# A change to a kernel

A Trainium2 kernel in raw Bass. Each change is traced through the code before it is run; then its result is given, and at the end why.

## The inputs

The reference program's inputs, by name, type and shape:

~~~text
L0_attn_x: float32 [2, 1024, 128]
L0_attn_Wq: float32 [4, 128, 128]
L0_attn_bq: float32 [4, 128]
L0_attn_Wk: float32 [4, 128, 128]
L0_attn_bk: float32 [4, 128]
L0_attn_Wv: float32 [4, 128, 128]
L0_attn_bv: float32 [4, 128]
L0_attn_Wo: float32 [4, 128, 128]
L0_attn_bo: float32 [4, 128]
L0_attn_u_bias: float32 [4, 16, 8]
L0_attn_W1: float32 [4, 512, 128]
L0_attn_b1: float32 [4, 512]
L0_attn_W2: float32 [4, 128, 512]
L0_attn_b2: float32 [4, 128]
L0_attn_ln1_w: float32 [4, 128]
L0_attn_ln1_b: float32 [4, 128]
L0_attn_ln2_w: float32 [4, 128]
L0_attn_ln2_b: float32 [4, 128]
L0_ffn_W: float32 [128, 128]
L0_ffn_b: float32 [128]
L0_ffn_lora_down: float32 [4, 100]
L0_ffn_lora_up: float32 [50, 4]
L0_ffn_down_aux: float32 [100, 128]
L0_ffn_up_aux: float32 [128, 50]
L1_attn_wq: float32 [16, 64, 128]
L1_attn_wk: float32 [16, 64, 128]
L1_attn_wv: float32 [16, 64, 128]
L1_attn_wo: float32 [128, 1024]
L1_ffn_gate_w: float32 [8, 128]
L1_ffn_wg: float32 [8, 128, 176]
L1_ffn_wu: float32 [8, 128, 176]
L1_ffn_wd: float32 [8, 176, 128]
L1_ffn_swg: float32 [128, 352]
L1_ffn_swu: float32 [128, 352]
L1_ffn_swd: float32 [352, 128]
~~~

## The kernel

This version passes the check below. Parts that the changes do not touch are left out, as marked.

~~~python
from contextlib import ExitStack
import numpy as np
import concourse.bass as bass
from concourse import mybir
F32 = mybir.dt.float32
BF16 = mybir.dt.bfloat16
ALU = mybir.AluOpType
ACT = mybir.ActivationFunctionType
AX_X = mybir.AxisListType.X
P = 128
NB, S, D = 2, 1024, 128
T = NB * S
NT = T // P
CH = 512
NC = T // CH
TPC = CH // P
LAYERS, H0, HD0, FF = 4, 16, 8, 512
NTB, CB = NT // NB, NC // NB
GH = 4
NG = NB * H0 // GH
GPB = NG // NB
NF = FF // P
TERMS = [(0, 0), (0, 1), (0, 2), (1, 0), (1, 1), (2, 0)]
HALF = len(TERMS) * HD0
KROWS = 2 * HALF
KMAX = KROWS + 2
SB_ = S // P
SCALE0 = HD0 ** -0.5
NEG = -1.0e30
H1, HD1 = 16, 64
KFULL = 96
SCALE1 = HD1 ** -0.5
NE, INTER, SHARED = 8, 176, 352
HID = NE * INTER + SHARED
NHC = -(-HID // P)
LORA_R, LORA_D, LORA_U = 4, 100, 50
WQ, WQS, WK, WV, WO = range(5)
VC = ["bq", "bqs", "u", "us", "bk", "ln1w", "ln1b", "ln2w", "ln2b", "b1_0", "b1_1", "b1_2", "b1_3"]
COL = {n: i for i, n in enumerate(VC)}
NVC = len(VC)
VB = {"bv": 0, "bo": 1, "b2": 2}
SB_ = S // P
STEPS = [(c, jb, max(c * CH, jb * P), (c + 1) * CH - max(c * CH, jb * P))
         for c in range(S // CH) for jb in range((c + 1) * TPC)]
NS = len(STEPS)
DIAG = [jb * P >= c * CH for c, jb, _, _ in STEPS]
C_END = [max(s for s in range(NS) if STEPS[s][0] == c) for c in range(S // CH)]
ATILES = [(ib, k0, min((ib + 1) * P - k0, CH), (ib + 1) * P - k0 <= CH)
          for ib in range(SB_) for k0 in range(0, (ib + 1) * P, CH)]
LAG = 2
SLOTS = NS + LAG
A_LIST = [(r, *a) for a in ATILES for r in range(GH)]
NA = len(A_LIST)
A_SLOTS = [5, 5, 5, 7, 5, 5, 5, 4, 4, 3]
A_FROM = [sum(A_SLOTS[:i]) for i in range(len(A_SLOTS) + 1)]
T_SLOT = [C_END[0] + LAG + 2, SLOTS - 1]
M_SLOT = len(A_SLOTS) - 1
assert A_FROM[-1] == NA
NEXT_SLOT = {("X", 0): 1, ("X", 1): 2, ("O", 0): 3, ("O", 1): 4, ("L", 0): 9, ("L", 1): 10}
def group_items(last):
    out = []
    for slot in range(SLOTS):
        if not last:
            if slot < len(A_SLOTS):
                out += [(slot, "A", i) for i in range(A_FROM[slot], A_FROM[slot + 1])]
            if slot == M_SLOT:
                out.append((slot, "M", 0))
        if last:
            out += [(slot, *x) for x, at_slot in NEXT_SLOT.items() if at_slot == slot]
        out += [(slot, "T", c) for c in range(S // CH) if T_SLOT[c] == slot]
    return out
V_LN, V_PROJ, V_A = NC, 3 * NC, NA + 1
V_GROUP = V_A + S // CH
V_ATT = V_A + (NG - 1) * V_GROUP + len(group_items(True))
V_LAYER = V_LN + V_PROJ + V_ATT + 4 * NC - len(NEXT_SLOT)
V_START = 2 * NC + 3
LN_AT = [b * 3 * CB + x for b in range(NB) for x in range(CB)]
Q_AT = [b * 3 * CB + CB + 2 * x for b in range(NB) for x in range(CB)]
V_G0 = V_LN + V_PROJ + V_A
V_POST = V_LN + V_PROJ + V_ATT
A_K, A_B, A_G = NC // 2, NS * GH // 2, 2 * NF
A_LAYER = A_K + NG * A_B + A_G
USES = [len(range(u, NG, 3)) for u in range(3)]
# ... lines 84 to 86 left out
LAG_T, LAG_V = 2, 3
V_TILES = CH // HD1
V1_PROJ = NC + NT // V_TILES
P_SLOT = LAG_V
HALVES = S // CH
POST1 = {("X", 0): 7, ("Y", 0): 8, ("X", HALVES): 9, ("Y", HALVES): 10, ("X", 1): 11, ("Y", 1): 12,
         ("X", HALVES + 1): 15, ("Y", HALVES + 1): 16}
X_BUF = {0: 0, HALVES: 1, 1: 0, HALVES + 1: 1}
def blocks1(n):
    return [(b, kb, (i * TPC + kb) * P) for i, (b, ib) in enumerate(STEPS1[n]) for kb in range(ib + 1)]
# ... lines 97 to 100 left out
            def step(lag):
                n = slot - lag
                return None if n >= NS1 or (n < 0 and first and not u) else (u - (n < 0), n % NS1)
# ... lines 104 to 117 left out
def vec_only(items):
    return [x for x in items if x[0] != "S"]
def place(first, last, kind, u, which):
    own, before = vec_only(pair_items(first, last)), vec_only(pair_items(False, False))
    if (kind, u, which) in own:
        return own.index((kind, u, which))
    return before.index((kind, u + 2, which)) - len(before)
V_R = V_START + LAYERS * V_LAYER
V_MOE = V_R + NC + 1 + NC
MOE_J = 2 * NC
MOE_TURNS = NHC // 2
assert NE + 1 <= 32 and KFULL == 3 * 32
MOE_V = 2 * MOE_J
V_H = V_MOE + MOE_TURNS * MOE_V
V_P0 = V_H + V1_PROJ
V_P1 = V_P0 + len(vec_only(pair_items(True, False)))
V_PAIR = len(vec_only(pair_items(False, False)))
A_MOE = LAYERS * A_LAYER
A_H = A_MOE + MOE_TURNS * MOE_J
# ... lines 137 to 139 left out
def at(items, kind, which):
    return [i for i, (_, k, w) in enumerate(items) if (k, w) == (kind, which)][0]
def m_item(g):
    return V_G0 - 1 if g == 0 else V_G0 + (g - 1) * V_GROUP + at(group_items(False), "M", 0)
def t_item(g, c):
    return V_G0 + g * V_GROUP + at(group_items(g == NG - 1), "T", c)
LN_LAST = "last"
def post_at(kind, c):
    if kind == "W":
        return V_POST + 3 * (NC - CB) + c
    if c < CB:
        return V_G0 + (NG - 1) * V_GROUP + at(group_items(True), kind, c)
    return V_POST + "XOL".index(kind) * (NC - CB) + c - CB
N_ROUTE = 31
def down_at(j):
    return 2 * j + 2 if j < MOE_J - 1 else 2 * MOE_J - 1
def up_at(j):
    return max(2 * j - 1, 0)
def build(nc, x_d, wa_d, w1_d, w2_d, vc_d, vb_d, wt_d, fb_d, ld_d, da_d, lu_d, ua_d, rot_d, pos_d,
          qkv1_d, wo1_d, gate_d, moe_d, out_d):
    q_scr = nc.dram_tensor("q_scr", [NB, H0, KROWS, S], BF16, kind="Internal").ap()
    k_scr = nc.dram_tensor("k_scr", [NB, H0, HALF, S], BF16, kind="Internal").ap()
    p_scr = nc.dram_tensor("p_scr", [3, HD0, S], BF16, kind="Internal").ap()
    with ExitStack() as ctx:
        def sb(name, shape, dt=F32):
            return ctx.enter_context(nc.sbuf_tensor(name, shape, dt))
        def sem(name):
            return ctx.enter_context(nc.semaphore(name))
        vecb = [ctx.enter_context(nc.psum_tensor(f"vecb{i}", [P, CH], F32)) for i in range(2)]
        actb = [ctx.enter_context(nc.psum_tensor(f"actb{i}", [P, 2, CH], F32)) for i in range(2)]
        ctxb = ctx.enter_context(nc.psum_tensor("ctxb", [P, 2, CH], F32))
# ... lines 171 to 208 left out
        wtf = sb("wtf", [P, NT, 3, 32])
        ownb = sb("ownb", [KFULL, 2, P], BF16)
        hid = big[:, :].rearrange("p (m t) -> p m t", m=NF)
        rtmp, kf = hid[:, 2, :], hid[:, 3, :]
        qf = xn[:, :, :].rearrange("p t d -> p (t d)")
        rf = att[:, :, :].rearrange("p t d -> p (t d)")
# ... lines 215 to 219 left out
        mw = vst[:, :, :, :, :].rearrange("p u a b c -> p (u a b c)")[:, 0:2 * 4 * P].rearrange("p (u d) -> p u d", u=2)
        wT = kst[0:KFULL, 2, 0:T // S, :].rearrange("p u t -> p (u t)")
        moeb = pbuf[:, 0:6 * CH].rearrange("p (x u t) -> p x u t", x=3, u=2)
        prob1 = pbuf[:, 0:BUF1 * S].rearrange("p (u t) -> p u t", u=BUF1)
# ... lines 224 to 229 left out
        def s(name):
            if name not in names:
                names[name] = sem(name)
            return names[name]
        def vec_read(idx):
            return idx + 3
        act_read = vec_read
        def ln_count(n, b):
            return NB * 2 * LAYERS + 3 + b if n is LN_LAST else NB * n + b
        def alone(eng, name):
            eng.sem_inc(s(name), 1)
        block = ctx.enter_context(nc.Block())
        UNITS = [(b, w) for b in range(NB) for w in ("k", "q", "r")]
        NU, NW = len(UNITS), len(UNITS) // NB
        SCR = 3 * len(TERMS)
# ... lines 245 to 257 left out
        POS_DMAS = 1 + len(TERMS)
        @block.sync
        def _(sp):
            def load(dst, src, name):
                sp.dma_start(dst, src).then_inc(s(name), 16)
# ... lines 263 to 281 left out
            def stack_load(g):
                u, (b, hg) = g % 3, divmod(g, GPB)
                hs = slice(hg * GH, (hg + 1) * GH)
                load(qst[0:KROWS, u], q_scr[b, hs].rearrange("h r t -> r h t"), f"stack_in{u}")
                load(kst[HALF:KROWS, u], k_scr[b, hs].rearrange("h r t -> r h t"), f"stack_in{u}")
# ... lines 287 to 289 left out
            def next_weights(l):
                sp.wait_ge(s("vec_full"), V_START + l * V_LAYER + post_at("O", NC - 1) + 1)
                load(wa[:, :, :], wa_d[l + 1], "weights_in")
                sp.wait_ge(s("bias_added"), 2 * l + 2)
                load(vb[:, :, :], vb_d[l + 1], "weights_in")
                sp.wait_ge(s("act_read"), act_read((l + 1) * A_LAYER - 1))
                load(vc[:, :], vc_d[l + 1], "weights_in")
                load(w1[:, :], w1_d[l + 1], "weights_in")
                sp.wait_ge(s("vec_full"), V_START + (l + 1) * V_LAYER)
                load(w2[:, :, :], w2_d[l + 1], "w2_in")
            def layer(l, last):
                for n, (b, w) in enumerate(UNITS):
                    col = slice(b * S, (b + 1) * S)
                    if n == NW:
                        sp.wait_ge(s("scr_out0"), 16 * SCR * (l + 1))
                        for g in range(2):
                            stack_load(g)
                        sp.wait_ge(s("vec_read"), vec_read(V_START + l * V_LAYER + V_LN + 2 * NC - 1))
                        stack_load(2)
                    for part in range(3):
                        if part < 2:
                            sp.wait_ge(s(("part1", "part2")[part]), l * NU + n + 1)
                        else:
                            sp.wait_ge(s(f"part3_{b}"), l * NW + n % NW + 1)
                        for t, (qpart, kpart) in enumerate(TERMS):
                            if (kpart if w == "k" else qpart) == part:
                                row = t * HD0 + (HALF if w == "q" else 0)
                                load((k_scr if w == "k" else q_scr)[b, :, row:row + HD0, :],
                                     parts[w][:, part, col], f"scr_out{b}")
                for g in range(NG):
                    sp.wait_ge(s("vec_read"), vec_read(V_START + l * V_LAYER + m_item(g)))
                    for k in range(2):
                        load(qst[KROWS + k:KROWS + k + 1, g % 3].rearrange("p h (i t) -> p (h i) t", t=P),
                             nm[:, k, :], "maxrow_in")
                    if 1 <= g and g + 2 < NG:
                        sp.wait_ge(s("act_full"), l * A_LAYER + A_K + g * A_B)
                        if g + 2 == GPB:
                            sp.wait_ge(s("scr_out1"), 16 * SCR * (l + 1))
                        stack_load(g + 2)
                if not last:
                    next_weights(l)
            with sp.Fori(0, LAYERS - 1) as l:
                layer(l, False)
            layer(LAYERS - 1, True)
            sp.wait_ge(s("vec_read"), vec_read(V_R - 1))
            load(vc[:, 0:NE], gate_d, "gate_in")
            for u in range(2):
                load(mw[:, u, :], moe_d[u], f"moe_in{u}")
            with sp.Fori(1, MOE_TURNS) as i:
                for u in range(2):
                    sp.wait_ge(s("vec_full"), V_MOE + (i - 1) * MOE_V + down_at((u + 1) * NC - 1) + 1)
                    load(mw[:, u, :], moe_d[i * 2 + u], f"moe_in{u}")
            def head_weights(hd, par):
                load(w1[:, par * 3 * HD1:(par + 1) * 3 * HD1], qkv1_d[hd], f"head_in{par}")
            def pair_weights(j, base, first, last):
                for u in range(2):
                    if not last:
                        sp.wait_ge(s("vec_full"), V_P0 if first and not u else
                                   base + place(first, last, "P", u - 1, V1_PROJ - 1) + 1)
                        head_weights(2 * j + u + 2, u)
                    if not u:
                        if not first:
                            sp.wait_ge(s("vec_full"), base + place(first, last, "Y", -1, HALVES + 1) + 1)
                        load(wa[:, 0, :], wo1_d[j], "wo_in")
            for u in range(2):
                head_weights(u, u)
            pair_weights(0, V_P0, True, False)
            with sp.Fori(1, H1 // 2 - 1) as j:
                pair_weights(j, V_P1 + (j - 1) * V_PAIR, False, False)
            pair_weights(H1 // 2 - 1, V_P1 + (H1 // 2 - 2) * V_PAIR, False, True)
            sp.wait_ge(s("vec_read"), vec_read(V_P1 + (H1 // 2 - 2) * V_PAIR
                                               + len(vec_only(pair_items(False, True))) - 1))
            load(out_d.rearrange(tok, p=P), res[:, :, :], "out_done")
            sp.wait_ge(s("out_done"), 16)
        @block.gpsimd
        def _(pool):
            pool.memset(ident[:, :], 0.0).then_inc(s("pool_zero"), 1)
            pool.memset(amask[:, :], 0.0).then_inc(s("pool_zero"), 1)
            pool.memset(vst[:, :, :, :, :], 0.0).then_inc(s("pool_zero"), 1)
            pool.memset(half[:, :], -0.5).then_inc(s("half_set"), 1)
            pool.memset(identb[:, :], 0.0).then_inc(s("pool_zero"), 1)
            pool.memset(bmask[:, :], 0.0).then_inc(s("pool_zero"), 1)
            pool.wait_ge(s("pool_zero"), 5)
            pool.affine_select(out=identb[:, :], in_=identb[:, :], compare_op=ALU.not_equal, fill=1.0, base=0,
                               pattern=[[-1, P]], channel_multiplier=1).then_inc(s("ident_set"), 1)
            pool.affine_select(out=bmask[:, :], in_=bmask[:, :], compare_op=ALU.is_ge, fill=NEG, base=0,
                               pattern=[[1, P]], channel_multiplier=-1).then_inc(s("ident_set"), 1)
            pool.affine_select(out=ident[:, :], in_=ident[:, :], compare_op=ALU.not_equal, fill=1.0, base=0,
                               pattern=[[-1, P]], channel_multiplier=1).then_inc(s("ident_set"), 1)
            pool.affine_select(out=amask[:, CH - P:CH], in_=amask[:, CH - P:CH], compare_op=ALU.is_ge, fill=NEG,
                               base=0, pattern=[[-1, P]], channel_multiplier=1).then_inc(s("amask_set"), 1)
            pool.memset(vst[:, :, :, :, HD0:HD0 + 1].rearrange("p u a h o -> p (u a h) o"), 1.0)\
                .then_inc(s("ones_set"), 1)
            pool.wait_ge(s("half_set"), 1)
            def ln_rstd(n, b, eps):
                k, tiles = ln_count(n, b), slice(b * NTB, (b + 1) * NTB)
                pool.wait_ge(s("ln_aggr"), NTB * (k + 1))
                alone(pool, "pool_seen")
                pool.tensor_scalar(vare[:, tiles], mv[:, tiles, 1], eps, None, ALU.add).then_inc(s("ln_eps"), 1)
                pool.wait_ge(s("ln_eps"), k + 1)
                pool.tensor_tensor(rstd[:, tiles], vare[:, tiles], half[:, tiles], ALU.pow)\
                    .then_inc(s("ln_rstd"), 1)
            for b in range(NB):
                ln_rstd(0, b, 1e-5)
            ln_rstd(1, 0, 1e-6)
            pool.wait_ge(s("pos_part1"), 1)
            pool.tensor_tensor(kf[0:HD0, 0:S], kf[0:HD0, 0:S], kp[0:HD0, 0, 0:S],
                               ALU.subtract).then_inc(s("pos_remainder"), 1)
            pool.wait_ge(s("pos_part2"), 1)
            pool.tensor_tensor(kp[0:HD0, 2, 0:S], kf[0:HD0, 0:S], kp[0:HD0, 1, 0:S],
                               ALU.subtract).then_inc(s("pos_part3"), 1)
            pool.memset(kst[KROWS:KMAX, :, :, :].rearrange("p u h t -> p (u h t)"), 1.0).then_inc(s("ones_set"), 1)
            pool.wait_ge(s("ones_set"), 2)
            with pool.Fori(0, LAYERS) as l:
                ln_rstd(1 + 2 * l, 1, 1e-6)
                split(pool, l, 1)
                def add_row(which, n_ln):
                    pool.wait_ge(s("ln_xn"), NT * (n_ln + 1))
                    row = vb[:, which:which + 1, :].to_broadcast([P, NT, D])
                    pool.tensor_tensor(h[:, :, :], h[:, :, :], row, ALU.add).then_inc(s("bias_added"), 1)
                def stage_v(g):
                    b, hg = divmod(g, GPB)
                    pool.wait_ge(s("prob_read"), 3 + (l * NG + max(g - 1, 0)) * NS)
                    alone(pool, "pool_seen")
                    src = vtok[:, b * SB_:(b + 1) * SB_, hg * GH * HD0:(hg + 1) * GH * HD0]
                    pool.tensor_copy(vst[:, g % 2, :, :, 0:HD0],
                                     src.rearrange("p t (h d) -> p t h d", h=GH)).then_inc(s("vst_ready"), 1)
                pool.wait_ge(s("vec_read"), vec_read(V_START + l * V_LAYER + V_LN + V_PROJ - 1))
                for g in range(2):
                    stage_v(g)
                pool.wait_ge(s("weights_in"), 64 * (l + 1))
                add_row(VB["bo"], 1 + 2 * l)
                for g in range(2, NG):
                    stage_v(g)
                for b in range(NB):
                    ln_rstd(2 + 2 * l, b, 1e-6)
                add_row(VB["b2"], 2 + 2 * l)
                ln_rstd(3 + 2 * l, 0, 1e-6)
            for b in range(NB):
                ln_rstd(LN_LAST, b, 1e-5)
            with pool.Fori(0, MOE_TURNS) as i:
                for u in range(2):
                    pool.wait_ge(s(f"moe_in{u}"), 16 * (i + 1))
                    pool.wait_ge(s("act_full"), A_MOE + i * MOE_J - (1 - u) * NC)
                    alone(pool, "pool_seen")
                    pool.tensor_copy(ownb[:, u, :], mw[0:KFULL, u, 3 * P:4 * P]).then_inc(s("owner_ready"), 1)
        @block.scalar
        def _(act):
            act.sem_inc(s("act_read"), 2)
            act.sem_inc(s("ctx_read"), 2)
            act.wait_ge(s("pos_in"), 16)
            act.activation(kp[0:HD0, 0, 0:S], kf[0:HD0, 0:S], ACT.Copy).then_inc(s("pos_part1"), 1)
            act.wait_ge(s("pos_remainder"), 1)
            act.activation(kp[0:HD0, 1, 0:S], kf[0:HD0, 0:S], ACT.Copy).then_inc(s("pos_part2"), 1)
            act.wait_ge(s("pos_out"), 16)
            with act.Fori(0, LAYERS) as l:
                base = l * A_LAYER
                vbase = V_START + l * V_LAYER
                act.wait_ge(s("weights_in"), 64 * (l + 1))
                def first_part(b, w):
                    col = slice(b * S, (b + 1) * S)
                    if w == "k":
                        act.wait_ge(s("act_full"), base + b + 1)
                        act.activation(kf[:, col], actb[b % 2][:, :, :].rearrange("p a t -> p (a t)"),
                                       ACT.Identity, bias=vc[:, COL["bk"]:COL["bk"] + 1])\
                            .then_inc(s("act_read"), 1)
                        act.wait_ge(s("act_read"), act_read(base + b))
                    else:
                        act.wait_ge(s("vec_read"), vec_read(vbase + Q_AT[(b + 1) * CB - 1] + 1))
                    act.activation(parts[w][:, 0, col], whole[w][:, col], ACT.Copy).then_inc(s("part1"), 1)
                def second_part(n):
                    b, w = UNITS[n]
                    col = slice(b * S, (b + 1) * S)
                    act.wait_ge(s(f"remainder{b}"), l * NW + n % NW + 1)
                    act.activation(parts[w][:, 1, col], whole[w][:, col], ACT.Copy).then_inc(s("part2"), 1)
                for n in range(NU):
                    first_part(*UNITS[n])
                    if n % NW:
                        second_part(n - 1)
                    if n % NW == NW - 1:
                        second_part(n)
                act.wait_ge(s("scr_out1"), 16 * SCR * (l + 1))
                for g in range(NG):
                    def evacuate(c):
                        act.wait_ge(s("prob_read"), 3 + (l * NG + g) * NS + C_END[c] + 1)
                        if g:
                            act.wait_ge(s("vec_full"), vbase + t_item(g - 1, c) + 1)
                        act.activation(osb[:, c, :], ctxb[:, c, :], ACT.Copy).then_inc(s("ctx_read"), 1)
                    for st, (c, jb, i0, w) in enumerate(STEPS):
                        act.wait_ge(s("prob_read"), (l * NG + g) * NS + st + 1)
                        for pr in range(GH // 2):
                            k = A_K + g * A_B + st * (GH // 2) + pr
                            act.wait_ge(s("act_full"), base + k + 1)
                            act.activation(prob[:, (g * NS + st) % 3, 2 * pr:2 * pr + 2, 0:w],
                                           actb[k % 2][:, :, 0:w], ACT.Exp, scale=SCALE0).then_inc(s("act_read"), 1)
                        if st == C_END[0] + LAG:
                            evacuate(0)
                    evacuate(1)
                for n in range(A_G):
                    cp, m = divmod(n, NF)
                    k = A_K + NG * A_B + n
                    act.wait_ge(s("act_full"), base + k + 1)
                    act.activation(hid[:, m, cp * 2 * CH:(cp + 1) * 2 * CH],
                                   actb[k % 2][:, :, :].rearrange("p a t -> p (a t)"), ACT.Gelu,
                                   bias=vc[:, COL["b1_0"] + m:COL["b1_0"] + m + 1]).then_inc(s("act_read"), 1)
            act.wait_ge(s("route"), 3)
            act.activation(wr[:, 1], wr[:, 1], ACT.Exp).then_inc(s("route_exp"), 1)
            with act.Fori(0, MOE_TURNS) as i:
                for j in range(MOE_J):
                    act.wait_ge(s("act_full"), A_MOE + i * MOE_J + j + 1)
                    act.activation(moeb[:, 0, j % 2, :], actb[j % 2][:, 0, :], ACT.Silu).then_inc(s("silu"), 1)
                    act.activation(moeb[:, 1, j % 2, :], actb[j % 2][:, 1, :], ACT.Copy).then_inc(s("act_read"), 1)
            def pair_exp(j, base, first, last):
                for kind, u, n in pair_items(first, last):
                    if kind != "S":
                        continue
                    k = (2 * j + u) * NS1 + n
                    act.wait_ge(s("max1_ready"), k + 1)
                    if n >= BUF1 or u or not first:
                        un, m = u - (n < BUF1), (n - BUF1) % NS1
                        x = -(-len(blocks1(m)) // TPC) - 1
                        act.wait_ge(s("vec_full"), base + place(first, last, "T", un, (m, x)) + 1)
                    if u or not first:
                        act.wait_ge(s("vec_read"), vec_read(base + place(first, last, "V", u - 1, n)))
                    src, dst = pairs[n % BUF1][:, :, :].rearrange("p u t -> p (u t)"), prob1[:, n % BUF1, :]
                    for i, (b, ib) in enumerate(STEPS1[n]):
                        col = slice(i * CH, i * CH + (ib + 1) * P)
                        ins = act.activation(dst[:, col], src[:, col], ACT.Exp, bias=nmax[:, n, i:i + 1],
                                             accum_out=zsum[:, n, i:i + 1])
                    ins.then_inc(s("act_read"), 1)
            pair_exp(0, V_P0, True, False)
            with act.Fori(1, H1 // 2 - 1) as j:
                pair_exp(j, V_P1 + (j - 1) * V_PAIR, False, False)
            pair_exp(H1 // 2 - 1, V_P1 + (H1 // 2 - 2) * V_PAIR, False, True)
        @block.tensor
        def _(pe):
            pe.sem_inc(s("prob_read"), 3)
            pe.wait_ge(s("ident_set"), 3)
            def vec_bank(idx, par):
                pe.wait_ge(s("vec_read"), idx + 1)
                return vecb[par % 2]
            def transposes(idx, par, src, c, n_ln):
                pe.wait_ge(s("ln_xn"), NTB * ln_count(n_ln, 0) + TPC * (c + 1))
                bank = vec_bank(idx, par)
                for j in range(TPC):
                    mm = pe.transpose(bank[:, j * P:(j + 1) * P], src[:, c * TPC + j, :], ident[:, :])
                mm.then_inc(s("vec_full"), 1)
            def add_mask(scores):
                return pe.matmul(scores, identb[:, :], bmask[:, :], start=False, stop=True)
            for c in range(NC):
                transposes(c, c, h, c, 0)
            pe.wait_ge(s("lora_in"), 96)
            k = NC
            bank = vec_bank(k, k)
            pe.matmul(bank[0:LORA_R, 0:D], lws[0:LORA_D, 0:LORA_R], lw[0:LORA_D, 0, :], start=True,
                      stop=True).then_inc(s("vec_full"), 1)
            bank = vec_bank(k + 1, k + 1)
            pe.wait_ge(s("vec_read"), vec_read(k))
            pe.matmul(bank[0:LORA_U, 0:D], lws[0:LORA_R, LORA_R:LORA_R + LORA_U], lw[0:LORA_R, 1, :], start=True,
                      stop=True).then_inc(s("vec_full"), 1)
            bank = vec_bank(k + 2, k + 2)
            pe.wait_ge(s("vec_read"), vec_read(k + 1))
            pe.matmul(bank[:, 0:D], lw[0:LORA_U, 2, :], lws[0:LORA_U, LORA_R + LORA_U:], start=True,
                      stop=True).then_inc(s("vec_full"), 1)
            pe.wait_ge(s("vec_read"), vec_read(k + 2))
            for c in range(NC):
                idx = k + 3 + c
                bank = vec_bank(idx, idx)
                for j in range(TPC):
                    t = c * TPC + j
                    mm = pe.matmul(bank[:, j * P:(j + 1) * P], xnT[:, t * P:(t + 1) * P], lw[:, 0, :],
                                   start=True, stop=True)
                mm.then_inc(s("vec_full"), 1)
            with pe.Fori(0, LAYERS) as l:
                vbase = V_START + l * V_LAYER
                abase = l * A_LAYER
                def vbank(k):
                    return vec_bank(vbase + k, V_START + k)
                def dense(k, w, c):
                    bank = vbank(k)
                    pe.matmul(bank[:, :], w, xnT[:, c * CH:(c + 1) * CH], start=True,
                              stop=True).then_inc(s("vec_full"), 1)
# ... lines 572 to 592 left out
                def pass_a(g, k, i):
                    r, ib, k0, w, _ = A_LIST[i]
                    if i == 0:
                        pe.wait_ge(s(f"stack_in{g % 3}"), 32 * (l * USES[g % 3] + g // 3 + 1))
                    bank = vbank(k)
                    pe.matmul(bank[:, 0:w], qst[0:KROWS, g % 3, r, ib * P:(ib + 1) * P],
                              kst[0:KROWS, g % 3, r, k0:k0 + w], start=True, stop=True).then_inc(s("vec_full"), 1)
                def maxima(g, k):
                    bank = vbank(k)
                    pe.wait_ge(s("max_ready"), l * NG + g + 1)
                    pe.transpose(bank[0:GH * SB_, 0:P], mxa[:, :, :].rearrange("p h i -> p (h i)"),
                                 ident[:, :]).then_inc(s("vec_full"), 1)
# ... lines 605 to 617 left out
                def pv(g, st):
                    c, jb, i0, w = STEPS[st]
                    if st == 0:
                        pe.wait_ge(s("vst_ready"), l * NG + g + 1)
                    if jb == 0:
                        pe.wait_ge(s("ctx_read"), (l * NG + g) * (S // CH) + c + 1)
                    pe.wait_ge(s("act_read"), act_read(abase + A_K + g * A_B + 2 * st + 1))
                    for r in range(GH):
                        mm = pe.matmul(ctxb[32 * r:32 * r + 32, c, i0 - c * CH:CH], vst[:, g % 2, jb, r, :],
                                       prob[:, (g * NS + st) % 3, r, 0:w], start=(jb == 0), stop=(st == C_END[c]))
                    mm.then_inc(s("prob_read"), 1)
                def turn(g, k, c):
                    bank = vbank(k)
                    pe.wait_ge(s("ctx_read"), 2 + (l * NG + g) * (S // CH) + c + 1)
                    for j in range(TPC):
                        mm = pe.transpose(bank[:, j * P:(j + 1) * P], osb[:, c, j * P:(j + 1) * P], ident[:, :])
                    mm.then_inc(s("vec_full"), 1)
# ... lines 635 to 639 left out
                def contexts(c):
                    bank = vbank(post_at("X", c))
                    pe.wait_ge(s("vec_read"), vec_read(vbase + t_item((c // CB + 1) * GPB - 1, c % CB)))
                    for j in range(TPC):
                        mm = pe.transpose(bank[:, j * P:(j + 1) * P], att[:, c * TPC + j, :], ident[:, :])
                    mm.then_inc(s("vec_full"), 1)
                def project_out(c):
                    bank = vbank(post_at("O", c))
                    pe.wait_ge(s("vec_read"), vec_read(vbase + post_at("X", c)))
                    for j in range(TPC):
                        t = c * TPC + j
                        mm = pe.matmul(bank[:, j * P:(j + 1) * P], xnT[:, t * P:(t + 1) * P], wa[:, WO, :],
                                       start=True, stop=True)
                    mm.then_inc(s("vec_full"), 1)
                def second_norm(c):
                    k = post_at("L", c)
                    transposes(vbase + k, V_START + k, xn, c, 2 + 2 * l)
# ... lines 657 to 703 left out
                for c in range(NC):
# ... lines 705 to 708 left out
                    for j in range(TPC):
                        t = c * TPC + j
                        for m in range(NF):
                            mm = pe.matmul(bank[:, j * P:(j + 1) * P], hid[:, m, t * P:(t + 1) * P], w2[:, m, :],
                                           start=(m == 0), stop=(m == NF - 1))
                    mm.then_inc(s("vec_full"), 1)
            for c in range(NC):
                transposes(V_R + c, V_R + c, xn, c, LN_LAST)
            pe.wait_ge(s("vec_read"), vec_read(V_R + NC - 1))
            pe.wait_ge(s("gate_in"), 16)
# ... lines 719 to 724 left out
            for c in range(NC):
                idx = V_R + NC + 1 + c
                bank = vec_bank(idx, idx)
                for j in range(TPC):
                    mm = pe.transpose(bank[0:KFULL, j * P:(j + 1) * P],
                                      wtf[:, c * TPC + j, :, :].rearrange("p k e -> p (k e)"), ident[:, :])
                mm.then_inc(s("vec_full"), 1)
            pe.wait_ge(s("vec_read"), vec_read(V_MOE - 1))
            with pe.Fori(0, MOE_TURNS) as i:
                def down(j):
                    u, c = divmod(j, NC)
                    k = down_at(j)
                    bank = vec_bank(V_MOE + i * MOE_V + k, V_MOE + k)
                    pe.wait_ge(s("vec_read"), vec_read(V_MOE + i * MOE_V + up_at(j)))
                    for x in range(TPC):
                        mm = pe.matmul(bank[:, x * P:(x + 1) * P], moeb[:, 2, j % 2, x * P:(x + 1) * P],
                                       mw[:, u, 2 * P:3 * P], start=True, stop=True)
                    mm.then_inc(s("vec_full"), 1)
# ... lines 743 to 760 left out
            def project(idx, par_v, par, turn, n):
                wt = w1[:, par * 3 * HD1:(par + 1) * 3 * HD1]
                if n == 0:
                    pe.wait_ge(s(f"head_in{par}"), 16 * (turn + 1))
                bank = vec_bank(idx, par_v)
                if n < NC:
                    mm = pe.matmul(bank[:, :], wt[:, 0:2 * HD1], xnT[:, n * CH:(n + 1) * CH], start=True, stop=True)
                else:
                    for j in range(V_TILES):
                        t = (n - NC) * V_TILES + j
                        mm = pe.matmul(bank[:, j * HD1:(j + 1) * HD1], xnT[:, t * P:(t + 1) * P],
                                       wt[:, 2 * HD1:3 * HD1], start=True, stop=True)
                mm.then_inc(s("vec_full"), 1)
            def scores1(k, par, n):
                pe.wait_ge(s("act_read"), A_H + k + 3 - BUF1)
                pair = pairs[n % BUF1][:, :, :].rearrange("p u t -> p (u t)")
                for i, (b, ib) in enumerate(STEPS1[n]):
                    q = hid[0:KFULL, 2 * par, b * S + ib * P:b * S + (ib + 1) * P]
                    for k0 in range(0, (ib + 1) * P, CH):
                        k1 = min(k0 + CH, (ib + 1) * P)
                        mm = pe.matmul(pair[:, i * CH + k0:i * CH + k1], q,
                                       hid[0:KFULL, 2 * par + 1, b * S + k0:b * S + k1],
                                       start=True, stop=k1 <= ib * P)
                    mm = pe.matmul(pair[:, i * CH + ib * P:i * CH + (ib + 1) * P], bmask[:, :], identb[:, :],
                                   start=False, stop=True)
                mm.then_inc(s("act_full"), 1)
            pe.wait_ge(s("zeros1_set"), 1)
            pe.wait_ge(s("ctx_read"), CX0)
            pe.wait_ge(s("act_read"), A_H + 2)
            for n in range(V1_PROJ):
                project(V_H + n, V_H + n, 0, 0, n)
            def pair(j, base, pbase, first, last):
                v = 0
                for kind, u, x in pair_items(first, last):
# ... lines 795 to 810 left out
                    if kind == "V":
                        m = -(-len(blocks1(x)) // TPC) - 1
                        pe.wait_ge(s("vec_read"), vec_read(base + place(first, last, "T", u, (x, m))))
                        for i, (b, kb, _) in enumerate(blocks1(x)):
                            slot = [y for y, (bb, _) in enumerate(STEPS1[x]) if bb == b][0]
                            mm = pe.matmul(bank[:, slot * HD1:(slot + 1) * HD1], probT[:, x % BUF1, i * P:(i + 1) * P],
                                           vh[par][:, b * SB_ + kb, 0:HD1], start=(kb == 0),
                                           stop=(kb == STEPS1[x][slot][1]))
                        mm.then_inc(s("vec_full"), 1)
# ... lines 820 to 839 left out
        def _(dve):
            dve.sem_inc(s("vec_read"), 2)
            def full(idx):
                dve.wait_ge(s("vec_full"), idx + 1)
            def own(idx):
                dve.wait_ge(s("vec_read"), idx + 2)
            def ln_stats(n, b, src):
                k, tiles = ln_count(n, b), range(b * NTB, (b + 1) * NTB)
                if not isinstance(n, int) or n or b:
                    dve.wait_ge(s("ln_xn"), NTB * (k - b))
                for t in tiles:
                    dve.bn_stats(stats[:, t, :], src[:, t, :]).then_inc(s("ln_stat"), 1)
                dve.wait_ge(s("ln_stat"), NTB * (k + 1))
                alone(dve, "dve_seen")
                for t in tiles:
                    dve.bn_aggr(mv[:, t, :], stats[:, t, :]).then_inc(s("ln_aggr"), 1)
            def ln_apply(n, b, src, dst):
                dve.wait_ge(s("ln_rstd"), ln_count(n, b) + 1)
                for t in range(b * NTB, (b + 1) * NTB):
                    dve.tensor_scalar(dst[:, t, :], src[:, t, :], mv[:, t, 0:1], rstd[:, t:t + 1],
                                      ALU.subtract, ALU.mult).then_inc(s("ln_xn"), 1)
# ... lines 861 to 889 left out
            def row_max(bank, out, w, diagonal):
                if diagonal:
                    alone(dve, "dve_seen")
                    return dve.tensor_tensor_reduce(bank[:, 0:w], bank[:, 0:w], amask[:, CH - w:CH], 1.0, NEG,
                                                    ALU.add, ALU.max, out)
                return dve.tensor_reduce(out, bank[:, 0:w], AX_X, ALU.max)
            with dve.Fori(0, LAYERS) as l:
                vbase = V_START + l * V_LAYER
                def bank_of(k):
                    return vecb[(V_START + k) % 2]
                def affine(k, c, w, b):
                    full(vbase + k)
                    dve.tensor_scalar(xnT[:, c * CH:(c + 1) * CH], bank_of(k)[:, :], vc[:, COL[w]:COL[w] + 1],
                                      vc[:, COL[b]:COL[b] + 1], ALU.mult, ALU.add).then_inc(s("vec_read"), 1)
# ... lines 904 to 940 left out
                def maximum(k, i):
                    r, ib, k0, w, diagonal = A_LIST[i]
                    full(vbase + k)
                    out = mxa[:, r, ib:ib + 1] if diagonal else mxb[:, r, ib - TPC:ib - TPC + 1]
                    row_max(bank_of(k), out, w, diagonal).then_inc(s("vec_read"), 1)
                def combine(g, k):
                    own(vbase + k)
                    dve.tensor_tensor(mxa[:, :, TPC:SB_], mxa[:, :, TPC:SB_], mxb[:, :, :],
                                      ALU.max).then_inc(s("max_ready"), 1)
                def negate(g, k):
                    full(vbase + k)
                    if g:
                        dve.wait_ge(s("maxrow_in"), 32 * (l * NG + g))
                    rows = bank_of(k)[0:GH * SB_, 0:P]
                    dve.tensor_scalar(nm[:, 0, :], rows, -1.0, None, ALU.mult).then_inc(s("nm_high"), 1)
                    dve.wait_ge(s("nm_high"), l * NG + g + 1)
                    dve.scalar_tensor_tensor(out=nm[:, 1, :], in0=rows, scalar=-1.0, in1=nm[:, 0, :],
                                             op0=ALU.mult, op1=ALU.subtract).then_inc(s("vec_read"), 1)
                def context(g, k, c):
                    full(vbase + k)
                    b, hg = divmod(g, GPB)
                    t = b * SB_ + c * TPC
                    v = bank_of(k)[:, :].rearrange("p (t h d) -> p t h d", t=TPC, h=GH)
                    own(vbase + k)
                    dve.reciprocal(rz[:, :, :], v[:, :, :, HD0]).then_inc(s("rz_ready"), 1)
                    dve.wait_ge(s("rz_ready"), (l * NG + g) * 2 + c + 1)
                    dve.tensor_tensor(
                        att[:, t:t + TPC, hg * GH * HD0:(hg + 1) * GH * HD0].rearrange("p t (h d) -> p t h d", h=GH),
                        v[:, :, :, 0:HD0], rz[:, :, :].unsqueeze(3).to_broadcast([P, TPC, GH, HD0]),
                        ALU.mult).then_inc(s("vec_read"), 1)
# ... lines 971 to 974 left out
                def add_to_h(k, c):
                    full(vbase + k)
                    part = h[:, c * TPC:(c + 1) * TPC, :]
                    dve.tensor_tensor(part, bank_of(k)[:, :].rearrange("p (t d) -> p t d", t=TPC), part,
                                      ALU.add).then_inc(s("vec_read"), 1)
                def contexts(c):
                    k = post_at("X", c)
                    full(vbase + k)
                    dve.tensor_copy(xnT[:, c * CH:(c + 1) * CH], bank_of(k)[:, :]).then_inc(s("vec_read"), 1)
                def project_out(c):
                    k = post_at("O", c)
                    dve.wait_ge(s("bias_added"), 2 * l + 1)
                    add_to_h(k, c)
                    if c % CB == CB - 1:
                        own(vbase + k + 1)
                        ln_stats(2 + 2 * l, c // CB, h)
                def second_norm(c):
                    if c % CB == 0:
                        ln_apply(2 + 2 * l, c // CB, h, xn)
                    affine(post_at("L", c), c, "ln2w", "ln2b")
                for g in range(NG):
                    for k, (_, kind, x) in enumerate(group_items(g == NG - 1)):
                        k += V_G0 + g * V_GROUP
                        if kind == "A":
                            maximum(k, x)
                        if kind == "M":
                            combine(g + 1, k)
                            negate(g + 1, k)
                        if kind == "T":
                            context(g, k, x)
                        if kind == "X":
                            contexts(x)
                        if kind == "O":
                            project_out(x)
                        if kind == "L":
                            second_norm(x)
                for stage in (contexts, project_out, second_norm):
                    for c in range(CB, NC):
                        stage(c)
                dve.wait_ge(s("bias_added"), 2 * l + 2)
                for c in range(NC):
                    k = post_at("W", c)
                    add_to_h(k, c)
                    if c == CB - 1:
                        own(vbase + k + 1)
                        ln_stats(3 + 2 * l, 0, h)
                    if c == NC - 2:
                        ln_apply(3 + 2 * l, 0, h, xn)
            own(V_R)
            dve.tensor_tensor(res[:, :, :], res[:, :, :], h[:, :, :], ALU.add).then_inc(s("res_ready"), 1)
            dve.wait_ge(s("res_ready"), 1)
            for b in range(NB):
                ln_stats(LN_LAST, b, res)
            for b in range(NB):
                ln_apply(LN_LAST, b, res, xn)
            for c in range(NC):
                full(V_R + c)
                dve.tensor_copy(xnT[:, c * CH:(c + 1) * CH], vecb[(V_R + c) % 2][:, :]).then_inc(s("vec_read"), 1)
            n_route = [0]
            def route(ins):
                n_route[0] += 1
                ins.then_inc(s("route"), 1)
                dve.wait_ge(s("route"), n_route[0])
            idx = V_R + NC
            full(idx)
            lg, e, e2, rank, key, sel1, sel2 = (wr[:, i] for i in range(7))
            def one(i):
                return wr[:, 7 + i // NE, :, i % NE]
            def wide(x):
                return x.unsqueeze(2).to_broadcast([P, NT, NE])
            mx, sm, rs, m1, km, m2, ds, rd = (one(i) for i in range(8))
            dve.tensor_copy(lg, vecb[idx % 2][:, 0:NT * NE].rearrange("p (t e) -> p t e", e=NE))\
                .then_inc(s("vec_read"), 1)
            own(idx + 1)
            for x in range(NE):
                ins = dve.memset(rank[:, :, x:x + 1], float(NE - x))
            route(ins)
            route(dve.tensor_reduce(mx, lg, AX_X, ALU.max))
            route(dve.tensor_tensor(e, lg, wide(mx), ALU.subtract))
            dve.wait_ge(s("route_exp"), 1)
            route(dve.tensor_reduce(sm, e, AX_X, ALU.add))
            route(dve.reciprocal(rs, sm))
            route(dve.tensor_tensor(e, e, wide(rs), ALU.mult))
            route(dve.tensor_reduce(m1, e, AX_X, ALU.max))
            def first_of(sel, vals, mval):
                route(dve.tensor_tensor(sel, vals, wide(mval), ALU.is_equal))
                route(dve.tensor_tensor(key, sel, rank, ALU.mult))
                route(dve.tensor_reduce(km, key, AX_X, ALU.max))
                route(dve.tensor_tensor(sel, key, wide(km), ALU.is_equal))
            first_of(sel1, e, m1)
            route(dve.scalar_tensor_tensor(out=e2, in0=sel1, scalar=-2.0, in1=e, op0=ALU.mult, op1=ALU.add))
            route(dve.tensor_reduce(m2, e2, AX_X, ALU.max))
            first_of(sel2, e2, m2)
            route(dve.tensor_tensor(ds, m1, m2, ALU.add))
            route(dve.tensor_scalar(ds, ds, 1e-20, None, ALU.add))
            route(dve.reciprocal(rd, ds))
            route(dve.tensor_tensor(sel1, sel1, sel2, ALU.add))
            route(dve.tensor_tensor(e, e, wide(rd), ALU.mult))
            route(dve.tensor_tensor(wt9[:, :, 0:NE], e, sel1, ALU.mult))
            route(dve.memset(wt9[:, :, NE:NE + 1], 1.0))
            route(dve.memset(wtb[:, :, :, :], 0.0))
            for k in range(3):
                part = wtb[:, :, k, 0:NE + 1]
                route(dve.tensor_copy(part, wt9[:, :, :]))
                if k < 2:
                    route(dve.tensor_tensor(wt9[:, :, :], wt9[:, :, :], part, ALU.subtract))
            route(dve.tensor_copy(wtf[:, :, :, :], wtb[:, :, :, :]))
            assert n_route[0] == N_ROUTE, n_route[0]
            for c in range(NC):
                idx = V_R + NC + 1 + c
                full(idx)
                dve.tensor_copy(wT[:, c * CH:(c + 1) * CH], vecb[idx % 2][0:KFULL, :]).then_inc(s("vec_read"), 1)
            with dve.Fori(0, MOE_TURNS) as i:
                def add_down(j):
                    c = j % NC
                    k = down_at(j)
                    full(V_MOE + i * MOE_V + k)
                    part = res[:, c * TPC:(c + 1) * TPC, :]
                    own(V_MOE + i * MOE_V + k - 1)
                    dve.tensor_tensor(part, vecb[(V_MOE + k) % 2][:, :].rearrange("p (t d) -> p t d", t=TPC), part,
                                      ALU.add).then_inc(s("vec_read"), 1)
                for j in range(MOE_J):
                    k = up_at(j)
                    full(V_MOE + i * MOE_V + k)
                    dve.wait_ge(s("act_read"), act_read(A_MOE + i * MOE_J + j))
                    hb = moeb[:, 2, j % 2, :]
                    dve.tensor_tensor(hb, moeb[:, 0, j % 2, :], vecb[(V_MOE + k) % 2][:, :],
                                      ALU.mult).then_inc(s("moe_hidden"), 1)
                    dve.wait_ge(s("moe_hidden"), i * MOE_J + j + 1)
                    dve.tensor_tensor(hb, hb, moeb[:, 1, j % 2, :], ALU.mult).then_inc(s("vec_read"), 1)
                    if j:
                        add_down(j - 1)
                add_down(MOE_J - 1)
            own(V_H)
            dve.memset(hid[HD1:KFULL, :, :], 0.0).then_inc(s("zeros1_set"), 1)
            def project(idx, par_v, par, n):
                full(idx)
                bank = vecb[par_v % 2]
                if n < NC:
                    col = slice(n * CH, (n + 1) * CH)
                    dve.tensor_scalar(hid[0:HD1, 2 * par, col], bank[0:HD1, :], SCALE1, None, ALU.mult)
                    dve.tensor_copy(hid[0:HD1, 2 * par + 1, col], bank[HD1:2 * HD1, :]).then_inc(s("vec_read"), 1)
                else:
                    t = (n - NC) * V_TILES
                    dve.tensor_copy(vh[par][:, t:t + V_TILES, 0:HD1],
                                    bank[:, :].rearrange("p (t d) -> p t d", d=HD1)).then_inc(s("vec_read"), 1)
            for n in range(V1_PROJ):
                project(V_H + n, V_H + n, 0, n)
            att_bi = att[:, :, :].rearrange("p (b i) d -> p b i d", b=NB)
            def pair(j, base, pbase, first, last):
                v = 0
                for kind, u, x in pair_items(first, last):
                    par = u % 2
                    if kind == "S":
                        k = (2 * j + u) * NS1 + x
                        dve.wait_ge(s("act_full"), A_H + k + 1)
                        w = (STEPS1[x][0][1] + 1) * P
                        src = pairs[x % BUF1]
                        if len(STEPS1[x]) > 1:
                            src = src[:, :, 0:w]
                        else:
                            src = src[:, :, :].rearrange("p u t -> p (u t)")[:, 0:w]
                        dve.tensor_reduce(nmax[:, x, 0:len(STEPS1[x])], src, AX_X, ALU.max,
                                          negate=True).then_inc(s("max1_ready"), 1)
                        continue
                    idx, bank = base + v, vecb[(pbase + v) % 2]
                    if kind == "P":
                        project(idx, pbase + v, 1 - par, x)
                    if kind == "T":
                        full(idx)
                        n, part = x
                        w = len(blocks1(n)[part * TPC:(part + 1) * TPC]) * P
                        dve.tensor_copy(probT[:, n % BUF1, part * CH:part * CH + w],
                                        bank[:, 0:w]).then_inc(s("vec_read"), 1)
                    if kind == "V":
                        full(idx)
                        m, ib = len(STEPS1[x]), STEPS1[x][0][1]
                        b0 = STEPS1[x][0][0]
                        dve.reciprocal(zsum[:, x, 0:m], zsum[:, x, 0:m]).then_inc(s("rz1_ready"), 1)
                        dve.wait_ge(s("rz1_ready"), (2 * j + u) * NS1 + x + 1)
                        dve.tensor_tensor(att_bi[:, b0:b0 + m, ib, par * HD1:(par + 1) * HD1],
                                          bank[:, 0:m * HD1].rearrange("p (b d) -> p b d", b=m),
                                          zsum[:, x, 0:m].unsqueeze(2).to_broadcast([P, m, HD1]),
                                          ALU.mult).then_inc(s("vec_read"), 1)
                    if kind == "X":
                        full(idx)
                        dve.tensor_copy(osb[:, X_BUF[x], :], bank[:, :]).then_inc(s("vec_read"), 1)
                    if kind == "Y":
                        full(idx)
                        part = res[:, x * TPC:(x + 1) * TPC, :]
                        dve.tensor_tensor(part, bank[:, :].rearrange("p (t d) -> p t d", t=TPC), part,
                                          ALU.add).then_inc(s("vec_read"), 1)
                    v += 1
            pair(0, V_P0, V_P0, True, False)
            with dve.Fori(1, H1 // 2 - 1) as j:
                pair(j, V_P1 + (j - 1) * V_PAIR, V_P1, False, False)
            pair(H1 // 2 - 1, V_P1 + (H1 // 2 - 2) * V_PAIR, V_P1, False, True)
def _rotations():
    m = HD0 // 2
    inv = (1.0 / 10000.0 ** (np.arange(0, HD0, 2, dtype=np.float32) / np.float32(HD0))).astype(np.float32)
    angle = inv.astype(np.float64)[:, None] * np.arange(S)[None, :]
    sin, cos = np.sin(angle), np.cos(angle)
    queries = np.stack([np.concatenate([sin, sin]), np.concatenate([cos, -cos])], 1)
    queries = np.tile(queries, (P // HD0, 1, 1))
    assert m * 2 == HD0
    return queries.astype(np.float32), np.concatenate([cos, sin]).astype(np.float32)
def kernel(**inputs):
    import concourse.bacc as bacc
    from concourse.bass_utils import run_bass_kernel_spmd
    a = {k: np.asarray(v) for k, v in inputs.items()}
    swap = np.arange(D).reshape(H0, 2, HD0 // 2)[:, ::-1].reshape(-1)
    def turned(name):
        return np.transpose(a["L0_attn_" + name], (0, 2, 1))
    wq = turned("Wq")
    u = a["L0_attn_u_bias"].reshape(LAYERS, D)
    bq = a["L0_attn_bq"]
    rows = [bq, bq[:, swap], u, u[:, swap]] + [a["L0_attn_" + n] for n in ("bk", "ln1_w", "ln1_b", "ln2_w", "ln2_b")]
    b1 = a["L0_attn_b1"].reshape(LAYERS, NF, P)
    rows += [b1[:, m] for m in range(NF)]
    queries, keys = _rotations()
    def experts(w, shared):
        out = np.zeros((D, NHC * P), np.float32)
        out[:, :NE * INTER] = np.transpose(w, (1, 0, 2)).reshape(D, NE * INTER)
        out[:, NE * INTER:HID] = shared
        return out.reshape(D, NHC, P).transpose(1, 0, 2)
    moe = np.zeros((NHC, P, 4 * P), np.float32)
    moe[:, :, 0:P] = experts(a["L1_ffn_wg"], a["L1_ffn_swg"])
    moe[:, :, P:2 * P] = experts(a["L1_ffn_wu"], a["L1_ffn_swu"])
    down = np.zeros((NHC * P, D), np.float32)
    down[:NE * INTER] = a["L1_ffn_wd"].reshape(NE * INTER, D)
    down[NE * INTER:HID] = a["L1_ffn_swd"]
    moe[:, :, 2 * P:3 * P] = down.reshape(NHC, P, D)
    owner = np.zeros((NE + 1, NHC * P), np.float32)
    owner[np.minimum(np.arange(NHC * P) // INTER, NE), np.arange(NHC * P)] = 1.0
    for k in range(3):
        moe[:, 32 * k:32 * k + NE + 1, 3 * P:4 * P] = owner.reshape(NE + 1, NHC, P).transpose(1, 0, 2)
    qkv1 = np.concatenate([np.transpose(a["L1_attn_" + n], (0, 2, 1)) for n in ("wq", "wk", "wv")], 2)
    wo1 = a["L1_attn_wo"].T.reshape(H1 // 2, 2 * HD1, D)
    arrays = {
        "x": a["L0_attn_x"].reshape(T, D),
        "wa": np.stack([wq, wq[:, :, swap], turned("Wk"), turned("Wv"), turned("Wo")], 2),
        "w1": turned("W1"),
        "w2": turned("W2").reshape(LAYERS, NF, P, D).transpose(0, 2, 1, 3),
        "vc": np.stack(rows, 2),
        "vb": np.broadcast_to(np.stack([a["L0_attn_" + n] for n in ("bv", "bo", "b2")], 1)[:, None],
                              (LAYERS, P, 3, D)),
        "wt": a["L0_ffn_W"].T,
        "fb": a["L0_ffn_b"],
        "ld": a["L0_ffn_lora_down"].T,
        "da": a["L0_ffn_down_aux"],
        "lu": a["L0_ffn_lora_up"].T,
        "ua": a["L0_ffn_up_aux"].T,
        "rot": queries,
        "pos": keys,
        "qkv1": qkv1,
        "wo1": wo1,
        "gate": a["L1_ffn_gate_w"].T,
        "moe": moe,
    }
    nc = bacc.Bacc("TRN2", target_bir_lowering=False, num_devices=1)
    feeds, args = {}, []
    for name, array in arrays.items():
        array = np.ascontiguousarray(array)
        feeds[f"in_{name}"] = array
        args.append(nc.dram_tensor(f"in_{name}", array.shape, mybir.dt.from_np(array.dtype),
                                   kind="ExternalInput").ap())
    args.append(nc.dram_tensor("out", [T, D], F32, kind="ExternalOutput").ap())
# ... lines 1242 to 1245 left out
~~~

## The check

Each version is built for the chip and then run in the instruction-level simulator with its race detector on. The run must end, and the outputs must be finite and agree with the reference within bounds. A version can fail by a data race, a semaphore race, a deadlock, NaN or inf, wrong values, a read of memory that it has not written, or a refusal by the build. The simulator fills memory that was never written with NaN and refuses most reads of bytes that still belong to an earlier tile. The race detector takes semaphore waits and drains, with what follows from them, as order. Queue order serves between TensorE's matmuls and transposes, except in the row-tile case below; on another engine it does not order a compute instruction's write after an earlier compute instruction's read, whatever the distance. It also counts as data races, when nothing orders them, two engines on one PSUM bank and 32-partition quadrant, reads included; two matmuls from different row tiles of one tiling mode into one bank and quadrant; and two Pool instructions in which different Q7 cores both read or both write the same 16 partitions, the cores being counted from each operand's start partition. A wait on an engine's compute instruction covers its earlier compute instructions. Most reads of SBUF or PSUM bytes last written under another tensor's name are refused, padding included.

## Change 1, to the kernel above

~~~diff
--- before.py
+++ after.py
@@ -427,6 +427,9 @@
                 ln_rstd(3 + 2 * l, 0, 1e-6)
             for b in range(NB):
                 ln_rstd(LN_LAST, b, 1e-5)
+            pool.wait_ge(s("ln_rstd"), ln_count(LN_LAST, 1) + 1)
+            pool.memset(hid[HD1:KFULL, :, :], 0.0).then_inc(s("zeros1_set"), 1)
+            pool.wait_ge(s("zeros1_set"), 1)
             with pool.Fori(0, MOE_TURNS) as i:
                 for u in range(2):
                     pool.wait_ge(s(f"moe_in{u}"), 16 * (i + 1))
@@ -1106,7 +1109,6 @@
                         add_down(j - 1)
                 add_down(MOE_J - 1)
             own(V_H)
-            dve.memset(hid[HD1:KFULL, :, :], 0.0).then_inc(s("zeros1_set"), 1)
             def project(idx, par_v, par, n):
                 full(idx)
                 bank = vecb[par_v % 2]
~~~

### Trace

1. The diff, in order.
Hunk one: after `ln_rstd(LN_LAST, b, 1e-5)`, Pool gains a wait on `ln_rstd`, a memset of `hid[HD1:KFULL, :, :]` (partitions 64 to 95) that increments `zeros1_set`, and a wait on that semaphore.
Hunk two: DVE loses the same memset and increment after `own(V_H)`; the `own(V_H)` wait stays. No PSUM bank, shape or index changes.

2. Count of the new wait. `ln_count(LN_LAST, 1)` is 2·2·4 + 3 + 1 = 20, so the wait asks for 21. Pool increments `ln_rstd` three times before its loop, four times in each of 4 layers, and twice after: 3 + 16 + 2 = 21. All increments come from Pool instructions already issued, so the wait ends exactly when the last `tensor_tensor` completes. It cannot stall on something behind it.

3. Could the memset overtake TensorE's reads of `hid` in the last layer? `hid` is read by `pe.matmul(..., hid[:, m, t * P:(t + 1) * P], w2[:, m, :]...)`.
DVE's `add_to_h(post_at("W", c), c)` waits `full(vbase + k)` for each of c = 0..3. Then `own(V_R)` waits for `vec_read` of V_R + 2; after the initial 2, that means reads 0..V_R-1 are done.
Only then come the `res` addition, `route`-free `ln_stats(LN_LAST, b, res)` and its `ln_aggr` increments. Pool's `pool.wait_ge(s("ln_aggr"), NTB * (k + 1))` for k = 20 asks 8·21 = 168, the whole total. The chain is TensorE read, `vec_full`, DVE, `ln_aggr`, Pool, memset. It holds.

4. ScalarE's Gelu writes to `hid` precede those matmuls; the wait line in front of the W matmuls lies in left-out lines 705 to 708, which the change does not touch. Earlier uses as `kf` and `rtmp` (DVE, Pool, ScalarE, DMA) belong to the layer phases; `act.wait_ge(s("scr_out1"), ...)` stands before the attention and Gelu work on ScalarE.

5. Does anything refill rows 64 to 95 between the new place and `scores1`? In the MoE, the printed views are `mw` in `vst`, `wT` in `kst`, `moeb` in `pbuf`, with `ownb` and `wtf` their own tensors. ScalarE writes `moeb` and, in the routing, `wr[:, 1]`; DVE writes `xn`, `xnT`, the routing buffers in `wr`, `wt9`, `wtb`, `wtf`, `wT`, `moeb`, `res` and, in the head projections, `vh`; Pool writes `ownb`; SP loads `mw`, `vc`, `w1`, `wa`. None names `hid`.
DVE's first later writes are `hid[0:HD1, ...]`, partitions 0 to 63, disjoint from the zeros. Lines 215 to 219 and 224 to 229 are left out; no printed line puts a live MoE buffer in `big`.

6. Readers. `scores1` reads `hid[0:KFULL]`. TensorE still has `pe.wait_ge(s("zeros1_set"), 1)` ahead of the head projections, and one increment now exists, from Pool. The wait has one source, so no second increment can meet it. The bytes are written under the same `hid` view, so the name is unchanged.

7. What order went with the removed increment? Formerly TensorE's wait also implied DVE had passed `own(V_H)`. Now the first `project(V_H, ...)` relies on `vec_bank(V_H)`, `vec_read` at V_H + 1: reads through V_H-2 are done, and V_H-2 is the last user of that parity's bank.
The next, V_H + 1, asks V_H + 2, so read V_H-1 is done. By the last, V_H + 5, everything older is covered. The `actb` and `ctxb` banks keep `act_read` A_H + 2 and `ctx_read` CX0.
ScalarE's Exp into `prob1`, which shares `pbuf` with `moeb`, waits on `max1_ready`, issued by DVE after its MoE loop. No order is missing.

8. Pool neighbours. The Trainium skill warns that consecutive Pool instructions are not a barrier between Q7 cores. Counted from start partition 64, cores 0 and 1 serve the memset, while cores 4 and 5 serve those partitions in full-height operations such as the preceding power.
The wait for 21 orders the memset after it. The new `zeros1_set` wait orders the following `ownb` copy after the memset. Older Pool writes into `kf` by `split` (partly unseen) lie before the whole chain of step 3.

9. Legality and progress: a Pool memset to SBUF, 32 partitions from 64, no PSUM operand, no new space. Pool's new waits are met by Pool itself, so TensorE and the MoE copies cannot wait in a circle.

10. The riskiest access is the early write to `hid`, closed by `own(V_R)` feeding `ln_aggr`. No fault was found; the residue is an unseen alias of `big`. The forecast is that the version passes.

Verdict before the run: it passes the check (chance of passing: 90 in 100).

### Result

The version passed the check.

## Why change 1 passed

A near version failed with a data race:

~~~text
RaceCondition: Serialization hazard (Pool instruction with Q7 core 4 writing SBUF partitions 64-79 then Pool instruction with Q7 core 0 writing SBUF partitions 64-79): the earlier instruction is Pool instruction #125 and engine Pool is only synchronized with Pool instructions through #124 when the current instruction issues; two Q7 cores both reading, or both writing, the same 16 SBUF partitions at the same time can corrupt data and hang the Pool engine (seen on trn2 hardware). Make the Pool engine wait for the earlier instruction's completion before it issues the current one.
Earlier instruction:
[cut]
~~~

From that version to this one:

~~~diff
--- before.py
+++ after.py
@@ -428,4 +428,5 @@
             for b in range(NB):
                 ln_rstd(LN_LAST, b, 1e-5)
+            pool.wait_ge(s("ln_rstd"), ln_count(LN_LAST, 1) + 1)
             pool.memset(hid[HD1:KFULL, :, :], 0.0).then_inc(s("zeros1_set"), 1)
             pool.wait_ge(s("zeros1_set"), 1)
~~~

The easiest break is the added Pool memset, which starts at partition 64. With Q7 cores counted from an operand's start partition, cores 0 and 1 write partitions 64 to 95. The instruction just before it, the `ALU.pow` `tensor_tensor` of `ln_rstd(LN_LAST, 1, 1e-5)`, starts at partition 0, so cores 4 and 5 write those same partitions. Queue order on Pool does not separate them.

The line `pool.wait_ge(s("ln_rstd"), ln_count(LN_LAST, 1) + 1)` does: it asks for 21, the total of 3 + 16 + 2 increments, reached only when that power completes. The near version differs only by lacking this line. Its message names core 4 then core 0, both writing partitions 64-79, with Pool synchronised only through #124. Likely #124 is the `vare` add, covered by the `ln_eps` wait, and #125 the power. The rule that two cores must not write the same 16 partitions unordered comes from the message.

The wait on `zeros1_set` after the memset does the same ahead of the `ownb` copy, which starts at partition 0. The move to an earlier place is safe because `own(V_R)` precedes the last `ln_stats`, whose `ln_aggr` total of 168 Pool awaits. Before the change the memset stood on DVE, so the Q7 question did not arise.

On a chip. No chip run of this version is shown, and a pass in the simulator leaves that open.

The trace in hindsight. The forecast was right. Step 8 decided it: it named cores 0 and 1 against 4 and 5 and the wait for 21; step 2's count of 21 and step 3's 168 recount correctly.

Step 4 is false where it says the earlier uses as `kf` and `rtmp` "belong to the layer phases": `kf` also serves the position set-up before the layer loop, as in `pool.tensor_tensor(kf[0:HD0, 0:S], ...)`.

Step 10 named the early write to `hid` as the riskiest access, while the near version's run shows the Q7 overlap as what failed when one line was missing. Steps 4, 5 and 8 rested in part on left-out lines (the W wait, the views of `big`, `split`); the pass settles those doubts for the simulator only.

To carry over. When a Pool instruction whose operand starts at a nonzero partition is put among full-height Pool instructions, map the Q7 cores from each operand's start and check for a completion wait on both sides of it.
